# A change to a kernel

A Trainium2 kernel in raw Bass. Each change is traced through the code before it is run; then its result is given, and at the end why.

## The inputs

The reference program's inputs, by name, type and shape:

~~~text
x: float32 [16, 128, 256]
ctx_512: float32 [16, 128, 64]
L0_attn_conv_w: float32 [8192, 1, 4]
L0_attn_w_qkv: float32 [256, 8192]
L0_attn_w_z: float32 [256, 4096]
L0_attn_w_b: float32 [256, 32]
L0_attn_w_a: float32 [256, 32]
L0_attn_w_out: float32 [4096, 256]
L0_attn_dt_bias: float32 [32]
L0_attn_A_log: float32 [32]
L0_attn_norm_w: float32 [128]
L0_ffn_Wr: float32 [256, 7]
L0_ffn_br: float32 [7]
L0_ffn_gate_bias: float32 [7]
L0_ffn_Wup: float32 [7, 256, 256]
L0_ffn_bup: float32 [7, 256]
L0_ffn_Wgate: float32 [7, 256, 256]
L0_ffn_bgate: float32 [7, 256]
L0_ffn_Wdown: float32 [7, 256, 256]
L0_ffn_bdown: float32 [7, 256]
L0_ffn_Wsu: float32 [256, 256]
L0_ffn_bsu: float32 [256]
L0_ffn_Wsg: float32 [256, 256]
L0_ffn_bsg: float32 [256]
L0_ffn_Wsd: float32 [256, 256]
L0_ffn_bsd: float32 [256]
~~~

## The kernel

This version passes the check below. Parts that the changes do not touch are left out, as marked.

~~~python
import concourse.bass as bass
from concourse import mybir
from contextlib import ExitStack
B, S, H = 16, 128, 256
HV, HK = 32, 16
NSTEP = 4 * HK
LAG3, LAG4 = 9, 10
EARLY = 8
SLOTS = 10
RING = 12
NT = NSTEP + LAG4
NEG = -1.0e30
C_ONE, C_NW, C_M2, C_MQ, C_M1, C_PH, C_MH = 0, 1, 2, 3, 7, 9, 13
C_NK, C_R2, C_SK, C_NQ, C_RR, C_XS = 24, 212, 144, 48, 112, 128
# ... lines 15 to 29 left out
zeros u1 u1_sb t64 t64_sb tt64 tt64_sb u2 u2_sb tt128 tt128_sb
z_mm z_silu v_proj v_tap3 v_conv v_silu v_tr vv d_mm delta o_mm og og_sq og_mm og_row og_tr xs rr out_mm y_v0 y_v1 y_add
# ... lines 32 to 36 left out
FIRST_PE = "s0 s2 s1 n o2 o0 s3 s4 s5 w0 o1 s6 s7 w1 w2"
FIRST_ACT = "s0 s1 s2 o2 n s3 s4 s5 o1 w1 s6 s7"
FIRST_DVE = "s0 s1 s2 o0 s3 s4 s5 w0 o1 s6 w2 s7"
RAMP_PE = "s0 s1 s2 n S6 S7 W3 W4 V0 w0 W6 T0 W7 s3 s4 s5 W5 w2 V1 w1 T1"
RAMP_ACT = "s0 W3 S6 S7 s1 W7 s2 W5 n s3 w1 s4 s5"
RAMP_DVE = "s0 S6 s1 S7 W4 E0 s2 w0 Z W6 X0 s4 s3 s5 w2 E1 X1"
LAST_PE = "s0 s1 s2 S6 S7 W3 W4 n V0 w0 W7 W6 T0 s3 W5 s4 s5 w1 w2 V1 s6 T1 s7 w3 w4 v0 w6 w7 r0 t0 w5 r1 v1"
LAST_ACT = "s0 W3 S6 S7 s1 W7 s2 W5 s4 s3 w1 s5 n w3 s6 s7 w7 r0 w5"
LAST_DVE = "s0 Z s1 S7 S6 W4 E0 s2 W6 X0 s3 s5 s4 w0 w2 E1 X1 s6 s7 w4 A e0 w6 x0 r1 p0 p1 e1 p2"
PE_ORDER = ("s0 s1 s2 T1 ua0 ua1 w0 w1 n r0 ub0 s3 s4 s5 r3 ub1 r4 ga0 w3 w4 ga1 w2 s6 s7 gb0 gb1 r1 v0 da0 t0 w6 "
            "da1 db0 w7 w5 db1 v1")
ACT_ORDER = "r2 s0 s1 ua0 s2 w1 ua1 r0 ub0 r3 n s3 s4 ub1 w3 s5 ga0 ga1 gb0 gb1 s6 s7 w5 w7"
DVE_ORDER = ("s0 s1 X1 s2 ua0 w0 A H1 r2 ua1 s3 s5 s4 ub0 r4 ub1 w4 O2 s6 w2 ga0 ga1 gb0 gb1 r1 s7 e0 p0 O3 da0 p1 "
# ... lines 50 to 94 left out
def decoder_layer(nc, x, ctx_kv, conv_w, w_qkv, w_z, w_b, w_a, w_out, dt_bias, a_log, norm_w,
# ... lines 96 to 103 left out
    with st:
# ... lines 105 to 112 left out
        def at(t, off, dims, p0=0, pn=128):
            w = width[t.name]
            return bass.AP(t, p0 * w + off, [[w, pn]] + [list(d) for d in dims])
# ... lines 116 to 118 left out
        def ps(i, off=0, dims=((1, 512),), p0=0, pn=128):
            return at(PS[i], off, dims, p0, pn)
        sem = {k: st.enter_context(nc.semaphore("s_" + k)) for k in SEMS}
# ... lines 122 to 131 left out
        Y = sb("Y", B, H)
# ... lines 133 to 136 left out
        WO = sb("WO", 2, 256)
# ... lines 138 to 140 left out
        Q2 = sb("Q2", 2, 4, 128)
        SZ = sb("SZ", 2, 4, 2, 128)
# ... lines 143 to 148 left out
        CW = sb("CW", 64, 4)
        IDN = sb("IDN", 128)
        TRI = sb("TRI", 128)
        SM = sb("SM", 244)
# ... lines 153 to 175 left out
        one = at(SM, C_ONE, [[1, 1]])
        pr8 = range(8)
        def q(off, dims, p0=0, pn=128):
            return at(A1, off, dims, p0, pn)
        def kq_buf(n):
            return A2 if n < 8 and n % 2 else A1
        def z_half(m, i):
            return at(SZ, (m % 2) * 1024 + i * 512, [[1, 512]])
        def slot(n, off, dims, p0=0, pn=128):
            return at(BP, (n % SLOTS) * 2048 + off, dims, p0, pn)
# ... lines 186 to 192 stand in the diff
            return at(TTF, (u % 2) * 1024 + off, dims, p0, pn)
        def raw(e8, off=0, n=1024):
            return at(BP, 2048 * 4 + 1024 * (e8 % 2) + off, [[1, n]])
        def halves(e8, off, n):
            return at(BP, 2048 * (5 + e8 % 2) + off, [[1, n]])
        def x2_hi(g, off, n):
            return at(X2, (g % 2) * 2048 + off, [[1, n]])
# ... lines 200 to 207 left out
        def s_buf(idx, off, n):
            return at(SZ, (idx % 2) * 1024 + off, [[1, n]])
# ... lines 210 to 213 left out
        with nc.Block() as block:
            @block.sync
            def _(sp):
# ... lines 217 to 222 left out
                sp.dma_start(at(SM, C_NW, [[1, 1]]), norm_w.rearrange("(p o) -> p o", o=1)).then_inc(sem["ld_small"], 16)
                sp.dma_start(at(SM, C_DT, [[1, 32]]),
                             dt_bias.rearrange("(o n) -> o n", o=1).broadcast_to([128, 32])).then_inc(sem["ld_small"], 16)
                sp.dma_start(at(SM, C_AL, [[1, 32]]),
# ... lines 227 to 246 left out
                def load_wo(hk):
                    if hk:
                        sp.wait_ge(sem["out_mm"], 16 * hk)
                    sp.dma_start(at(WO, 0, [[256, 2], [1, 256]]),
# ... lines 251 to 396 left out
            def _(pool):
# ... lines 398 to 406 left out
                def x1_pow(g):
                    pool.wait_ge(sem["ln_x1"], 3 * g + 3)
                    pool.tensor_tensor(q(Q_RS + 4 * g, [[1, 4]]), q(Q_RS + 4 * g, [[1, 4]]), at(SM, C_MH, [[1, 4]]),
                                       ALU.pow).then_inc(sem["ln_pow"], 1)
                def y_add(k):
                    yo = at(Y, 4 * (k % 4) * 256, full)
                    pool.wait_ge(sem["y_v0"], 4 * k + 4)
                    pool.wait_ge(sem["y_v1"], 4 * k + 4)
                    pool.tensor_tensor(yo, yo, at(Q2, 0, full), ALU.add).then_inc(sem["y_add"], 1)
                def scale_wo(hk):
                    w = at(WO, 0, [[1, 512]])
                    pool.wait_ge(sem["ld_wo"], 16 * (hk + 1))
                    if hk == 0:
                        pool.wait_ge(sem["ld_small"], 96)
                    pool.tensor_scalar(w, w, at(SM, C_NW, [[1, 1]]), 1.0, ALU.mult, ALU.mult).then_inc(sem["wo_scaled"], 1)
                def decay(n):
# ... lines 423 to 428 left out
                    pool.tensor_tensor(ap3, ap3, at(HJ, 4 * g * 32 + 2 * hk, [[1, 2], [32, 4], [0, 128]]),
                                       ALU.add).then_inc(sem["dec"], 1)
# ... lines 431 to 434 left out
                def block_keys(b):
# ... lines 436 to 441 left out
                    for hf in range(2):
                        pool.tensor_tensor(at(KB, (b % 2) * 1024 + hf * 512, [[128, 4], [1, 128]]),
                                           at(X, 512 + (b % 2) * 256 + hf * 128, [[0, 4], [1, 128]]),
                                           q(Q_MK, [[1, 4], [0, 128]]), ALU.mult).then_inc(sem["kb"], 1)
# ... lines 446 to 450 left out
                pool.memset(at(SM, C_M2, [[1, 1]]), 1.0).then_inc(cst, 1)
                select(at(SM, C_M2, [[1, 1]]), [[0, 1]], -64, 1, 0.0, ALU.is_ge, 7)
# ... lines 453 to 455 left out
                pool.memset(at(SM, C_PH, [[1, 4]]), 0.5).then_inc(cst, 1)
                pool.memset(at(SM, C_MH, [[1, 8]]), -0.5).then_inc(cst, 1)
# ... lines 458 to 462 left out
                                           halves(e8, part * 1024, 512), ALU.subtract).then_inc(sem["raw_lo"], 1)
                split_lo("kq", W_KQ, 0)
                decay(0)
                for n in range(NT):
                    m, k = n - LAG3, n - LAG4
                    vn = m + 1
                    s1, s3, sv = n < NSTEP, 0 <= m < NSTEP, 0 <= vn < NSTEP
                    if n % 4 == 3 and EARLY <= n and n + 1 < NSTEP:
# ... lines 471 to 476 stand in the diff
                        split_lo("z", W_Z, m // 4 + 1)
                    if n < EARLY:
                        decay(n + 1)
                        if n in (2, 6):
                            split_lo("kq", W_KQ, n // 4 + 1)
                    if 0 < k < NSTEP and k % 4 == 0:
                        scale_wo(k // 4)
                    if EARLY - 1 <= n and n + 2 < NSTEP:
                        decay(n + 2)
                    if n == 5:
                        split_lo("v", W_V, 0)
                        split_lo("z", W_Z, 0)
                        scale_wo(0)
                    if m == NSTEP - 1:
# ... lines 491 to 503 stand in the diff
                        buf = kq_buf(n)
                        pool.wait_ge(sem["kq_silu"], n + 1)
                        if n:
                            pool.wait_ge(sem["nq_mm"], n)
                        if 0 <= k:
                            pool.wait_ge(sem["y_add"], k + 1)
                        pool.tensor_tensor(at(Q2, 0, full), at(buf, 0, full), at(buf, 0, full), ALU.mult).then_inc(sem["sq"], 1)
                    if n % 4 == 0 and 4 <= n <= NSTEP:
# ... lines 512 to 515 left out
                        pool.tensor_tensor(at(SM, C_SK + (j % 2) * 16, [[4, 4], [1, 4]]), at(SM, C_NK, [[4, 4], [1, 4]]),
                                           at(SM, C_PH, [[0, 4], [1, 4]]), ALU.pow).then_inc(sem["sk"], 1)
                    if NSTEP - 4 <= k < NSTEP - 2:
                        x1_pow(k % 4)
                    if m == NSTEP - 2:
# ... lines 521 to 531 left out
                        for c, half in ((3, 8), (4, 4)):
                            pool.wait_ge(sem["cc"], c)
                            pool.tensor_tensor(q(Q_MK, [[1, half]]), q(Q_MK, [[1, half]]), q(Q_MK + half, [[1, half]]),
                                               ALU.add).then_inc(sem["cc"], 1)
# ... lines 536 to 538 left out
                for kind, a, i in POOL_STEPS:
# ... lines 540 to 545 left out
                    elif kind == "r0":
                        for kt in range(2):
# ... lines 548 to 552 left out
                            pool.tensor_tensor(x2_lo(a, kt * 512, 512), at(Q2, kt * 512, [[1, 512]]),
                                               x2_hi(a, kt * 512, 512).bitcast(f32), ALU.subtract).then_inc(sem["x2_lo"], 1)
                    elif kind == "u":
# ... lines 556 to 558 left out
                        pool.tensor_tensor(u_buf(a, i * 512, 512), u_hi(a, i * 512, 512).bitcast(f32),
                                           u_lo(a, i * 512, 512).bitcast(f32), ALU.add).then_inc(sem["u"], 1)
                    elif kind == "x":
                        pool.wait_ge(sem["ln0"], 3 * a + 3)
                        pool.tensor_tensor(q(Q_RS2, [[1, 1]]), q(Q_RS2, [[1, 1]]), at(SM, C_MH, [[1, 1]]),
                                           ALU.pow).then_inc(sem["pow0"], 1)
                    elif kind == "f":
                        for b in (4 * a + 2 * i, 4 * a + 2 * i + 1):
                            rs = q(Q_RS2 + 50 + b % 4, [[1, 1]])
                            pool.wait_ge(sem["ln1"], 3 * b + 3)
                            pool.tensor_tensor(rs, rs, at(SM, C_MH, [[1, 1]]), ALU.pow).then_inc(sem["pow1"], 1)
            @block.scalar
            def _(act):
                def split_hi(name, off, j):
# ... lines 573 to 579 left out
                    act.activation(at(WH, off, [[1, 512]]), at(WR, off, [[1, 512]]), ACT.Copy).then_inc(sem["hi_" + name], 1)
                def kq_tap3(n):
# ... lines 582 to 587 left out
                    for i, tile in enumerate((HK + n // 4, n // 4)):
                        act.wait_ge(sem["kq_proj"], 2 * n + 1 + i)
                        act.activation(at(kq_buf(n), i * 512, [[1, 512]]), ps(i), ACT.Copy,
                                       scale=at(CW, tile * 4 + 3, [[1, 1]])).then_inc(sem["kq_tap3"], 1)
# ... lines 592 to 594 left out
                def v_tap3(n, i):
# ... lines 596 to 599 left out
                        act.wait_ge(sem["sq"], 7 + 1)
                    act.wait_ge(sem["v_proj"], 2 * n + 1 + i)
                    act.activation(at(A2, i * 512, [[1, 512]]), ps(i), ACT.Copy,
                                   scale=at(CW, (32 + 2 * (n // 4) + i) * 4 + 3, [[1, 1]])).then_inc(sem["v_tap3"], 1)
                def y_head(k):
                    act.wait_ge(sem["rr"], k + 1)
                    act.wait_ge(sem["nq_mm"], min(k + LAG4, NSTEP))
# ... lines 607 to 615 stand in the diff
                    act.wait_ge(sem["z_mm"], 2 * m + 1 + i)
                    act.activation(z_half(m, i), ps(4 + i), ACT.Silu).then_inc(sem["z_silu"], 1)
                def squares(m, i):
                    act.wait_ge(sem["og"], 2 * m + 1 + i)
                    act.wait_ge(sem["o_mm"], 2 * m + 1 + i)
                    act.activation(at(DL, i * 512, [[256, 2], [128, 2], [1, 128]]), by_batch(SZ, (m % 2) * 1024, i),
                                   ACT.Square).then_inc(sem["og_sq"], 1)
                def x1_T(b):
# ... lines 624 to 628 left out
                    act.activation(at(X, (b % 2) * 256, [[1, 256]]), ps(t_bank(b), 0, [[1, 256]]), ACT.Copy,
                                   scale=8.0 ** -0.5).then_inc(sem["x1_T"], 1)
                    if b >= 2:
                        act.wait_ge(sem["kb"], 2 * (b - 1))
                    act.activation(at(X, 512 + (b % 2) * 256, [[1, 256]]), ps(t_bank(b), 256, [[1, 256]]), ACT.Copy).then_inc(sem["x1_T"], 1)
                def split_raw_hi(e8):
# ... lines 635 to 639 left out
                    for part in range(2):
                        act.activation(halves(e8, part * 1024, 512).bitcast(f32r), raw(e8, part * 512, 512), ACT.Copy).then_inc(sem["raw_hi"], 1)
                def u2_copy(n):
# ... lines 643 to 645 left out
                    act.activation(at(U2, 0, [[1, 512]], 64, 64), ps(7, 0, [[1, 512]], 64, 64), ACT.Copy,
                                   scale=-1.0).then_inc(sem["u2_sb"], 1)
                for i in range(8):
                    act.wait_ge(sem["x_raw"], i + 1)
                    act.activation(at(XH, x_part(i), [[1, 512]]), at(BP, x_part(i), [[1, 512]]), ACT.Copy).then_inc(sem["x_hi"], 1)
                    if i == 3:
                        split_hi("kq", W_KQ, 0)
                for h in range(2):
                    e = at(SZ, 1024 + h * 512, [[1, 512]])
                    act.wait_ge(sem["ab"], 2 * h + 2)
                    act.activation(e, at(SZ, h * 512, [[1, 512]]), ACT.Abs).then_inc(sem["pos"], 1)
                    act.wait_ge(sem["pos"], h + 1)
                    act.activation(e, e, ACT.Exp, scale=-1.0).then_inc(sem["e_ab"], 1)
                act.activation(at(SM, C_AL, [[1, 32]]), at(SM, C_AL, [[1, 32]]), ACT.Exp).then_inc(sem["a_exp"], 1)
# ... lines 660 to 663 left out
                for h in range(2):
                    act.wait_ge(sem["ln_u"], h + 1)
                    act.activation(at(DL, h * 512, [[1, 512]]), at(X, h * 512, [[1, 512]]), ACT.Exp, scale=-1.0).then_inc(sem["inv_u"], 1)
                for n in range(NT):
                    m, k = n - LAG3, n - LAG4
                    vn, wn = m + 1, m + 2
                    s1, s3, s4, sv = n < NSTEP, 0 <= m < NSTEP, 0 <= k < NSTEP, 0 <= vn < NSTEP
# ... lines 671 to 674 left out
                    if sv:
                        act.wait_ge(sem["u1"], vn + 1)
                        for i in range(2):
                            act.activation(at(U1, 0, [[1, 256]], 32 + 64 * i, 32), ps(6 + i, 0, [[1, 256]], 32 + 64 * i, 32), ACT.Copy,
                                           scale=-1.0).then_inc(sem["u1_sb"], 1)
                    if s4:
# ... lines 681 to 683 left out
                        act.activation(at(RRW, 0, [[1, 128]]), ps(2, 0, [[1, 128]]), ACT.Copy).then_inc(sem["og_row"], 1)
# ... lines 685 to 687 left out
                    if sv:
                        act.wait_ge(sem["tt64"], vn + 1)
                        for i in range(2):
                            act.activation(tt(vn, 32 + 64 * i, [[128, 8], [1, 32]], 64 * i, 32),
                                           ps(6 + i, 0, [[32, 8], [1, 32]], 64 * i, 32), ACT.Copy).then_inc(sem["tt64_sb"], 1)
                    if sv:
                        act.wait_ge(sem["t64"], vn + 1)
                        act.activation(at(TA, 0, [[64, 8], [1, 32]], 32, 32), ps(6, 256, [[1, 256]], 32, 32),
                                       ACT.Copy).then_inc(sem["t64_sb"], 1)
                    if s3:
                        z_silu(m, 0)
                    if s3:
                        z_silu(m, 1)
# ... lines 701 to 717 left out
                    if sv:
                        u2_copy(vn)
                    if s3:
                        act.wait_ge(sem["tt128"], m + 1)
                        act.activation(tt(m, 64, [[128, 8], [1, 64]], 0, 64), ps(6, 0, [[64, 8], [1, 64]], 0, 64),
                                       ACT.Copy).then_inc(sem["tt128_sb"], 1)
                    if not s1 and sv and vn % 4 == 3 and vn + 1 < NSTEP:
# ... lines 725 to 738 stand in the diff
                    if EARLY <= n and n % 2 == 0 and n + 1 < NSTEP:
                        decay_exp(n + 1)
                        if n + 2 < NSTEP:
                            decay_exp(n + 2)
                    if sv:
                        act.wait_ge(sem["v_conv"], 6 * vn + 6)
                        act.activation(at(A2, 0, full), at(A2, 0, full), ACT.Silu).then_inc(sem["v_silu"], 1)
                    if s3:
                        if s4:
                            act.wait_ge(sem["og_mm"], k + 1)
                        for i in range(2):
                            act.wait_ge(sem["d_mm"], 2 * m + 1 + i)
                            act.activation(at(DL, i * 512, [[1, 512]]), ps(4 + i), ACT.Copy).then_inc(sem["delta"], 1)
                    if EARLY <= n and n + 1 < NSTEP:
                        kq_tap3(n + 1)
                    if sv:
# ... lines 755 to 757 left out
                        for b in range(4):
                            act.wait_ge(sem["v_tr"], 2 * vn + 1 + b // 2)
                            act.activation(at(VV, b * 256, [[1, 256]]), ps(4 + b // 2, (b % 2) * 256, [[1, 256]]), ACT.Copy,
                                           scale=at(SM, C_SK + (vn % 8) * 4 + b, [[1, 1]])).then_inc(sem["vv"], 1)
# ... lines 762 to 765 left out
                    if m in (NSTEP - 3, NSTEP - 2):
                        act.wait_ge(sem["ld_ctx"], 16)
                        act.wait_ge(sem["o_mm"], 2 * (NSTEP - 5) + 2)
                        for g in range(2 * (m - NSTEP + 3), 2 * (m - NSTEP + 3) + 2):
                            act.activation(at(CX, 8 * g, [[32, 128], [1, 8]]), at(TI, 0, [[8, 128], [1, 8]]),
                                           ACT.Copy).then_inc(sem["ctx_rep"], 1)
                for kind, a, i in ACT_STEPS:
                    if kind == "o":
                        y_head(a + 1 - i)
# ... lines 775 to 782 left out
                    elif kind == "w" and i % 2:
# ... lines 784 to 786 left out
                        act.activation(at(WT, i * 512, [[1, 512]]), ps(w_bank(a, i)), ACT.Copy).then_inc(sem["wt_act"], 1)
                    elif kind == "n":
                        x1_T(a)
                    elif kind == "r0":
                        for kt in range(2):
# ... lines 792 to 795 left out
                            act.activation(at(Q2, kt * 512, [[1, 512]]), ps(2 + kt), ACT.Copy).then_inc(sem["x2_T"], 1)
                            if a >= 2:
                                act.wait_ge(sem["up"], 16 * (a - 1))
                            act.activation(x2_hi(a, kt * 512, 512), ps(2 + kt), ACT.Copy).then_inc(sem["x2_hi"], 1)
# ... lines 800 to 802 left out
                    elif kind == "r3":
# ... lines 804 to 806 left out
                        act.activation(at(U2, 0, [[1, 512]], 0, 8), ps(2, 0, [[1, 512]], 0, 8), ACT.Copy).then_inc(sem["p_T"], 1)
# ... lines 808 to 823 left out
            def _(dve):
                def tap(name, n, buf, tiles, s):
                    for i, tile in enumerate(tiles):
# ... lines 827 to 831 left out
                        dve.scalar_tensor_tensor(acc, ps(i, 0, [[128, 4], [1, 128 - s]]), at(CW, tile * 4 + 3 - s, [[1, 1]]), acc,
                                                 ALU.mult, ALU.add).then_inc(sem[name + "_conv"], 1)
# ... lines 834 to 838 left out
                def inverse(j):
# ... lines 840 to 844 left out
                    dve.scalar_tensor_tensor(at(TI, 1, [[66, 16]]), at(X, 1, [[66, 16]]), -1.0, at(RK, 0, [[2, 16]]), ALU.mult,
                                             ALU.mult).then_inc(inv, 1)
# ... lines 847 to 849 left out
                    dve.tensor_tensor(at(TI, 1, [[66, 16]]), at(TI, 1, [[66, 16]]), at(RK, 1, [[2, 16]]), ALU.mult).then_inc(inv, 1)
# ... lines 851 to 854 left out
                    for s in (2, 4, 8):
                        nb, blk = 16 // s, 66 * s
                        mid = ([s * s, nb * s], [1, s], [s, s])
                        for it in range(min(nb, s)):
# ... lines 859 to 865 left out
                            dve.tensor_tensor(at(TM, o, dims[0]), at(X, xo, dims[1]), at(TI, to, dims[2]), ALU.mult).then_inc(inv, 1)
# ... lines 867 to 869 left out
                        dve.tensor_reduce(at(UT, 0, [[1, nb * s * s]]), at(TM, 0, mid), AX.X, ALU.add,
# ... lines 871 to 873 left out
                        for it in range(min(nb, s)):
# ... lines 875 to 881 left out
                            dve.tensor_tensor(at(TM, o, dims[0]), at(TI, xo, dims[1]), at(UT, to, dims[2]), ALU.mult).then_inc(inv, 1)
# ... lines 883 to 885 left out
                        dve.tensor_reduce(at(TI, s, [[blk, nb], [32, s], [1, s]]), at(TM, 0, mid),
                                          AX.X, ALU.add, negate=True).then_inc(inv, 1)
                        done += 1
                        yield 100 + nb * s * s * s
                    for q4 in range(4):
                        k0, kn = 4 * q4, 16 - 4 * q4
                        dve.wait_ge(inv, done)
                        dve.tensor_tensor(at(TM, 0, [[16 * kn, 4], [16, kn], [1, 16]]), at(X, k0 * 32 + 16, [[0, 4], [32, kn], [1, 16]]),
                                          at(TI, k0 * 32 + k0, [[32, 4], [1, kn], [0, 16]]), ALU.mult).then_inc(inv, 1)
# ... lines 895 to 897 left out
                        dve.tensor_reduce(at(UT, k0, [[1, 4], [16, 16]]), at(TM, 0, [[16 * kn, 4], [1, 16], [16, kn]]), AX.X,
                                          ALU.add).then_inc(inv, 1)
                        done += 1
                        yield 100 + 64 * kn
                    for q4 in range(4):
                        i0, kn = 4 * q4, 4 * q4 + 4
                        dve.wait_ge(inv, done)
                        dve.tensor_tensor(at(TM, 0, [[16 * kn, 4], [16, kn], [1, 16]]),
                                          at(TI, 16 * 32 + 16 + i0, [[1, 4], [32, kn], [0, 16]]),
                                          at(UT, 0, [[0, 4], [16, kn], [1, 16]]), ALU.mult).then_inc(inv, 1)
# ... lines 908 to 910 left out
                        dve.tensor_reduce(at(TI, 16 + i0, [[1, 4], [32, 16]]), at(TM, 0, [[16 * kn, 4], [1, 16], [16, kn]]), AX.X,
                                          ALU.add, negate=True).then_inc(inv, 1)
# ... lines 913 to 916 left out
                def pump(room):
                    nonlocal spare
                    spare = min(spare, 0.0) + room * rate
                    while spare > 0 and under_way:
                        cost = next(under_way[0], 0)
                        if cost == 0:
                            under_way.pop(0)
                        spare -= cost
                def norm_x1(g):
# ... lines 926 to 936 left out
                    dve.tensor_scalar(q(Q_RS + 4 * g, [[1, 4]]), q(Q_AG + 8 * g + 1, [[2, 4]]), 1e-5, None,
                                      ALU.add).then_inc(sem["ln_x1"], 1)
                def apply_x1(g):
                    dve.wait_ge(sem["ln_pow"], g + 1)
                    for b in range(4 * g, 4 * g + 4):
                        dve.tensor_scalar(y_row(b), y_row(b), q(Q_AG + 2 * b, [[1, 1]]), q(Q_RS + b, [[1, 1]]),
                                          ALU.subtract, ALU.mult).then_inc(sem["x1"], 1)
                def norm_stats(b, stats, aggr, rs, ln):
# ... lines 945 to 948 left out
                    dve.tensor_scalar(q(rs, [[1, 1]]), q(aggr + 1, [[1, 1]]), 1e-5, None, ALU.add).then_inc(ln, 1)
                def norm_apply(b, aggr, rs, done, power):
                    dve.wait_ge(power, b + 1)
                    dve.tensor_scalar(y_row(b), y_row(b), q(aggr, [[1, 1]]), q(rs, [[1, 1]]), ALU.subtract,
                                      ALU.mult).then_inc(done, 1)
# ... lines 954 to 966 left out
                for half in range(2):
# ... lines 968 to 970 left out
                    dve.tensor_scalar(at(SZ, half * 512, [[64, 8], [1, 32]]), ps(4 + half, 0, [[64, 8], [1, 32]]), -1.0, None,
                                      ALU.mult).then_inc(sem["ab"], 1)
                    dve.tensor_tensor(at(SZ, half * 512 + 32, [[64, 8], [1, 32]]), ps(4 + half, 32, [[64, 8], [1, 32]]),
                                      at(SM, C_DT, [[0, 8], [1, 32]]), ALU.add).then_inc(sem["ab"], 1)
                for h in range(2):
                    dve.wait_ge(sem["e_ab"], h + 1)
                    dve.tensor_scalar(half_ap(TM, 0, h), half_ap(SZ, 1024, h), 1.0, None, ALU.add).then_inc(sem["u_ab"], 1)
# ... lines 978 to 981 left out
                def softplus(h):
                    e, u, lnu, rec, ab = (half_ap(SZ, 1024, h), half_ap(TM, 0, h), half_ap(X, 0, h), half_ap(DL, 0, h),
                                          half_ap(SZ, 0, h))
                    dve.wait_ge(sem["ln_u"], h + 1)
                    dve.tensor_scalar(u, u, -1.0, None, ALU.add).then_inc(spl, 1)
# ... lines 987 to 990 left out
                    dve.tensor_tensor(e, e, rec, ALU.mult).then_inc(spl, 1)
                    dve.wait_ge(spl, 6 * h + 3)
                    dve.tensor_tensor(e, e, lnu, ALU.add).then_inc(spl, 1)
                    dve.wait_ge(spl, 6 * h + 4)
                    dve.scalar_tensor_tensor(ab, ab, 0.0, e, ALU.max, ALU.add).then_inc(spl, 1)
# ... lines 996 to 998 left out
                    dve.scalar_tensor_tensor(at(TM, h * 512, [[32, 8], [1, 32]]), at(SZ, h * 512 + 32, [[64, 8], [1, 32]]), -1.0,
                                             at(SM, C_AL, [[0, 8], [1, 32]]), ALU.mult, ALU.mult).then_inc(spl, 1)
                def decay_base(h):
# ... lines 1002 to 1004 left out
                    dve.scalar_tensor_tensor(at(HJ, h * 256, [[32, 8], [1, 32]]), at(TM, h * 512 + 256, [[32, 8], [1, 32]]), -1.0,
                                             at(SZ, h * 512, [[64, 8], [1, 32]]), ALU.mult, ALU.subtract).then_inc(sem["hj"], 1)
# ... lines 1007 to 1010 left out
                def products(n, h):
# ... lines 1012 to 1015 left out
                    for v in range(2):
                        dve.tensor_tensor(slot(n, h * 1024 + v * 256, [[512, 2], [128, 2], [1, 128]]),
                                          ps(2 + h, 0, [[256, 2], [128, 2], [1, 128]]),
                                          at(EB, (n % 3) * 1024 + v * 512 + h * 256, [[128, 2], [0, 2], [1, 128]]),
                                          ALU.mult).then_inc(sem["bp"], 1)
                def y_head(k):
                    dve.wait_ge(sem["rr"], k + 1)
                    if k >= 4:
# ... lines 1024 to 1032 stand in the diff
                    dve.wait_ge(sem["o_mm"], 2 * m + 1 + i)
                    dve.tensor_tensor(z, z, ps(6 + i, 0, [[256, 2], [1, 256]]), ALU.mult).then_inc(sem["og"], 1)
                def mean_squares(k):
                    dve.wait_ge(sem["og_tr"], k + 1)
                    dve.wait_ge(sem["nq"], k // 4 + 1)
                    if k:
                        dve.wait_ge(sem["rr"], k)
                    dve.scalar_tensor_tensor(at(SM, C_XS, [[2, 4], [1, 2]]), ps(2, 128, [[32, 4], [1, 2]]), 1.0 / 128,
                                             at(SM, C_NQ + (k % RING) * 4, [[1, 4], [0, 2]]), ALU.mult,
                                             ALU.add).then_inc(sem["xs"], 1)
                def norm_rows(n):
# ... lines 1044 to 1048 left out
                    else:
                        dve.wait_ge(sem["nq_row"], n)
                        dve.tensor_tensor(at(NQR, 0, [[1, 128]]), at(NQR, 0, [[1, 128]]), ps(3, 0, [[1, 128]]),
                                          ALU.add).then_inc(sem["nq_row"], 1)
                def norm_sums(j):
# ... lines 1054 to 1056 left out
                    dve.tensor_scalar(at(SM, C_NK, [[4, 4], [1, 4]]), ps(3, 132, [[1, 4], [32, 4]]), 1e-6, None,
                                      ALU.add).then_inc(sem["nk"], 1)
                    dve.tensor_scalar(at(SM, C_NQ + (j % 3) * 16, [[4, 4], [1, 4]]), ps(3, 128, [[1, 4], [32, 4]]), 1e-6, 128e-6,
                                      ALU.add, ALU.mult).then_inc(sem["nq"], 1)
# ... lines 1061 to 1063 left out
                    dve.reciprocal(at(SM, C_R2, [[2, 16], [1, 2]]), at(SM, C_NK, [[1, 16], [0, 2]])).then_inc(sem["r2"], 1)
                    dve.wait_ge(sem["r2"], j + 1)
                    dve.transpose(at(RK, 0, [[1, 32]]), at(SM, C_R2, [[1, 32]])).then_inc(sem["rk"], 1)
                for n in range(NT):
                    m, k = n - LAG3, n - LAG4
                    vn = m + 1
                    s1, s3, s4, sv = n < NSTEP, 0 <= m < NSTEP, 0 <= k < NSTEP, 0 <= vn < NSTEP
                    rate = 1 if s1 else 2
                    if s1 and (n > EARLY or n == 0):
                        kq_tap(n, 2)
                    if s1:
                        if n > EARLY or n == 0:
                            kq_tap(n, 3)
                        if n == 0:
                            softplus(1)
                    if 1 <= n <= NSTEP:
# ... lines 1080 to 1089 stand in the diff
                        under_way.append(inverse(n // 4 - 1))
                    if sv:
                        v_tap(vn, 2)
                    if n < EARLY:
                        for s in (1, 2, 3):
                            kq_tap(n + 1, s)
                    if s1:
# ... lines 1097 to 1103 left out
                    pump(500)
                    if n % 4 == 3:
                        pump(50000)
                    if s4 and k < NSTEP - 2:
                        y_head(k)
                    pump(2000)
# ... lines 1110 to 1128 left out
                def top(f, c):
# ... lines 1130 to 1134 left out
                    dve.tensor_tensor(r(Q_T), r(Q_T), q(Q_W8, [[0, 4], [1, 7]]), ALU.mult).then_inc(rt, 1)
# ... lines 1136 to 1140 left out
                    dve.scalar_tensor_tensor(r(Q_BG), r(f), NEG, r(Q_BG), ALU.mult, ALU.add).then_inc(rt, 1)
                for kind, a, i in DVE_STEPS:
                    if kind == "o" and i == 0:
                        apply_x1(1)
                        y_head(a - 1)
                        norm_x1(2)
                    elif kind == "o" and i == 1:
                        y_head(a)
# ... lines 1149 to 1166 left out
                    elif kind == "x":
# ... lines 1168 to 1171 left out
                        dve.tensor_tensor(q(Q_XO + 128 * i, [[32, 4], [8, 4], [1, 8]]), ps(4, 0, [[32, 4], [128, 4], [1, 8]]),
                                          q(rc, [[4, 4], [1, 4], [0, 8]]), ALU.mult).then_inc(att, 1)
                        if i:
                            dve.wait_ge(att, 5 * a + 4)
                            dve.tensor_tensor(y_row(a), y_row(a), q(Q_XO, [[1, 256]]), ALU.add).then_inc(att, 1)
# ... lines 1177 to 1180 left out
                    elif kind == "r1":
                        c = 22 * a
                        dve.wait_ge(sem["gate_mm"], a + 1)
                        dve.tensor_tensor(r(Q_G), ps(1, 0, [[8, 4], [1, 7]]), q(Q_BR, [[0, 4], [1, 7]]), ALU.add).then_inc(rt, 1)
                        dve.wait_ge(rt, c + 1)
                        dve.tensor_tensor(r(Q_BG), r(Q_G), q(Q_GB, [[0, 4], [1, 7]]), ALU.add).then_inc(rt, 1)
# ... lines 1187 to 1192 left out
                    elif kind == "p2":
                        c = 22 * a
                        dve.wait_ge(rt, c + 14)
                        dve.tensor_tensor(r(Q_F1), r(Q_F1), r(Q_F2), ALU.add).then_inc(rt, 1)
                        dve.wait_ge(rt, c + 15)
                        dve.tensor_scalar(r(Q_F1), r(Q_F1), -NEG, NEG, ALU.mult, ALU.add).then_inc(rt, 1)
                        dve.wait_ge(rt, c + 16)
                        dve.tensor_tensor(r(Q_G), r(Q_G), r(Q_F1), ALU.add).then_inc(rt, 1)
# ... lines 1201 to 1204 left out
                    elif kind == "r2":
                        c = 22 * a + 19
                        dve.wait_ge(sem["route_exp"], a + 1)
                        dve.tensor_reduce(q(Q_S, [[1, 4]]), r(Q_T), AX.X, ALU.add).then_inc(rt, 1)
# ... lines 1209 to 1211 left out
                        dve.tensor_tensor(r(Q_P + 32 * (a % 2)), r(Q_T), rb(Q_S), ALU.mult).then_inc(rt, 1)
                    elif kind == "r4":
                        for j in range(2):
                            yo = at(Y, (4 * a + 2 * j) * 256, [[1, 512]])
                            dve.wait_ge(sem["bias_mm"], 2 * a + j + 1)
                            dve.wait_ge(sem["x2_T"], 2 * a + 2)
                            dve.tensor_tensor(yo, yo, ps(2 + j), ALU.add).then_inc(sem["y_bias"], 1)
                    elif kind == "u":
                        dve.wait_ge(sem["u_hi"], 2 * a + i + 1)
                        dve.scalar_tensor_tensor(u_lo(a, i * 512, 512), ps(i), q(Q_BUP + 8 * i + a % 8, [[1, 1]]),
                                                 u_hi(a, i * 512, 512).bitcast(f32), ALU.add, ALU.subtract).then_inc(sem["u_lo"], 1)
                    elif kind == "g":
# ... lines 1224 to 1226 left out
                        dve.tensor_tensor(s_ap, s_ap, u_buf(a, i * 512, 512), ALU.mult).then_inc(sem["glu"], 1)
                    elif kind == "d":
# ... lines 1229 to 1233 left out
                        for b in range(2):
                            yo = y_row(4 * g + 2 * i + b)
                            if e8:
                                dve.wait_ge(sem["y_exp"], 4 * (a - 1) + 2 * i + b + 1)
                            dve.scalar_tensor_tensor(yo, ps(i, b * 256, [[1, 256]]),
                                                     q(Q_P + 32 * (g % 2) + 8 * (2 * i + b) + e8, [[1, 1]]), yo, ALU.mult,
                                                     ALU.add).then_inc(sem["y_exp"], 1)
# ... lines 1241 to 1248 left out
            def _(pe):
# ... lines 1250 to 1275 left out
                def norms(n):
# ... lines 1277 to 1280 left out
                    for half in range(2):
                        for b in range(4):
                            t = pe.matmul(ps(3, 0, [[1, 128]], 32 * b, 32), at(PICK, 31 - n % 4 - 4 * (1 - half), [[1, 32]]),
                                          at(Q2, half * 512 + b * 128, [[1, 128]]), start=(half == 0), stop=(half == 1))
# ... lines 1285 to 1297 left out
                def og_sums_tr(k):
                    pe.wait_ge(sem["og_row"], k + 1)
                    if k:
                        pe.wait_ge(sem["xs"], k)
                    pe.transpose(ps(2, 128, [[1, 128]]), at(RRW, 0, [[1, 128]]), idn).then_inc(sem["og_tr"], 1)
                free = {0: (sem["v_conv"], 6 * NSTEP - 1), 1: (sem["v_conv"], 6 * NSTEP),
                        2: (sem["xs"], NSTEP), 3: (sem["bias_T"], 1), 4: (sem["delta"], 2 * NSTEP - 1),
# ... lines 1305 to 1346 left out
                    proj(4 + v, W_Z + 128 * v, m % 4).then_inc(sem["z_mm"], 1)
                def v_proj(n, i):
                    if n % 4 == 0 and i == 0:
                        pe.wait_ge(sem["lo_v"], n // 4 + 1)
                    if n + LAG3 - 1 < NSTEP:
                        pe.wait_ge(sem["kq_conv"], 6 * (n + LAG3 - 1) + 5 + i)
# ... lines 1353 to 1381 stand in the diff
                def u2(n, pr):
                    return pe.matmul(ps(7, pr * 64, [[1, 64]], 64, 64), slot(n, pr * 256 + 64, [[1, 64]], 0, 64),
                                     at(TA, pr * 64, [[1, 64]], 0, 64), start=True, stop=True)
                def deltas(m, i):
                    if i == 0:
# ... lines 1387 to 1393 stand in the diff
                        t = pe.matmul(ps(4 + i, j * 128, [[1, 128]]), tt(m, pr * 128, [[1, 128]]), at(VV, pr * 128, [[1, 128]]),
                                      start=True, stop=True)
                    t.then_inc(sem["d_mm"], 1)
                def outputs(m, i):
                    pe.wait_ge(sem["delta"], 2 * m + 1 + i)
# ... lines 1399 to 1405 stand in the diff
                        pr = 4 * i + j
                        t = pe.matmul(ps(6 + i, (j % 2) * 256 + (j // 2) * 128, [[1, 128]]), at(DL, pr * 128, [[1, 128]]),
                                      slot(m, pr * 256 + 128, [[1, 128]]), start=True, stop=True)
                    t.then_inc(sem["o_mm"], 1)
                decay_sums(0)
                for n in range(NT):
                    m, k = n - LAG3, n - LAG4
                    vn = m + 1
                    s1, s3, s4, sv = n < NSTEP, 0 <= m < NSTEP, 0 <= k < NSTEP, 0 <= vn < NSTEP
                    if s3:
                        z_proj(m, 0)
                    if sv:
                        pe.wait_ge(sem["ld_ta"], 48 * (vn + 1))
                        if m >= 1:
                            pe.wait_ge(sem["og"], 2 * m)
# ... lines 1421 to 1430 left out
                    if s4:
# ... lines 1432 to 1434 left out
                    if s4:
# ... lines 1436 to 1447 left out
                                              tt(vn, pr * 128 + r0, [[1, 32]], r0, 32), start=True, stop=True)
                        t.then_inc(sem["tt64"], 1)
                        v_proj(vn, 0)
                    if n % 4 == 0 and 4 <= n <= NSTEP:
                        norms_tr(n // 4 - 1)
                    if sv:
# ... lines 1454 to 1459 stand in the diff
                    if s3:
                        pe.wait_ge(sem["u2_sb"], m + 1)
                    for pr in pr8:
                        if s3:
                            t = tt128(m, pr)
                            if pr == 7:
# ... lines 1466 to 1470 left out
                    if s1:
                        buf = kq_buf(n)
                        pe.wait_ge(sem["kq_silu"], n + 1)
                        for b in range(4):
                            if n and b % 2 == 0:
                                pe.wait_ge(sem["bp"], 4 * (n - 1) + 2 + b)
                            if s4 and b == 0:
                                pe.wait_ge(sem["xs"], k + 1)
                            if n and b == 2:
                                pe.wait_ge(sem["nq_row"], n)
                                if n % 4 == 0:
                                    pe.wait_ge(sem["nq"], n // 4)
                            t = pe.matmul(ps(2 + b // 2, (b % 2) * 256, [[1, 256]]), at(buf, b * 128, [[1, 128]]),
                                          at(buf, b * 128, [[512, 2], [1, 128]]), start=True, stop=True)
# ... lines 1485 to 1491 stand in the diff
                        deltas(m, 1)
                    if n >= EARLY:
                        kq_proj(n + 1)
                    if sv:
                        pe.wait_ge(sem["v_silu"], vn + 1)
                        for b in range(4):
# ... lines 1498 to 1509 left out
                        outputs(m, 1)
                    if m == NSTEP - 2:
                        pe.wait_ge(sem["ld_c"], 144)
                        pe.wait_ge(sem["nq"], HK)
                        for c in range(4):
                            t = pe.transpose(ps(3, c * 8, [[1, 8]]), at(TM, 256 + 128 * c, [[1, 128]], 0, 8), at(IDN, 0, [[1, 8]], 0, 8))
# ... lines 1516 to 1522 stand in the diff
                            pe.wait_ge(sem["kb"], 2 * a + 2)
                        if i % 3 == 0:
                            for j in range(i, min(i + 3, 8)):
                                pe.wait_ge(*free[s_bank(a, j)])
                        pe.matmul(ps(s_bank(a, i)), at(X, (a % 2) * 256 + (i // 4) * 128, [[1, 128]], row, 32),
                                  at(KB, (a % 2) * 1024 + (i // 4) * 512, [[1, 512]], row, 32),
# ... lines 1529 to 1564 left out
                    elif kind == "r1":
                        pe.wait_ge(sem["x2_T"], 2 * a + 2)
                        pe.wait_ge(*free[1])
                        for b in range(4):
                            for kt in range(2):
                                t = pe.matmul(ps(1, b * 8, [[1, 7]]), at(Q2, kt * 512 + b * 128, [[1, 128]]),
# ... lines 1571 to 1637 left out
~~~

## The check

Each version is built for the chip and then run in the instruction-level simulator with its race detector on. The run must end, and the outputs must be finite and agree with the reference within bounds. A version can fail by a data race, a semaphore race, a deadlock, NaN or inf, wrong values, a read of memory that it has not written, or a refusal by the build. The simulator fills memory that was never written with NaN and refuses most reads of bytes that still belong to an earlier tile.

## Change 1, to the kernel above

~~~diff
--- before.py
+++ after.py
@@ -186,7 +186,9 @@
         def by_batch(t, off, i):
             return at(t, off + i * 256, [[128, 2], [512, 2], [1, 128]])
         def o_bank(k, b, v):
-            return 6 + v if k >= NSTEP - 2 else 4 + v + b // 2 * 2
+            return 6 + v if k >= NSTEP - 2 else 4 + 2 * v + b // 2
+        def o_count(k, b, v):
+            return 4 * k + (b // 2 * 2 + v if k >= NSTEP - 2 else 2 * v + b // 2) + 1
         def y_row(b):
             return at(Y, b * 256, [[1, 256]])
         def tt(u, off, dims, p0=0, pn=128):
@@ -471,6 +473,13 @@
                         split_lo("kq", W_KQ, n // 4 + 1)
                     for e8 in SPLITS.get(n, ()):
                         split_raw_lo(e8)
+                    if 0 <= k < NSTEP:
+                        pool.wait_ge(sem["xs"], k + 1)
+                        if k:
+                            pool.wait_ge(sem["y_v0"], 4 * k)
+                            pool.wait_ge(sem["y_v1"], 4 * k)
+                        pool.tensor_tensor(at(SM, C_RR, [[1, 8]]), at(SM, C_XS, [[1, 8]]), at(SM, C_MH, [[1, 8]]),
+                                           ALU.pow).then_inc(sem["rr"], 1)
                     if sv and vn % 4 == 3 and vn + 1 < NSTEP:
                         split_lo("v", W_V, vn // 4 + 1)
                     if s3 and m % 4 == 3 and m + 1 < NSTEP:
@@ -491,13 +500,6 @@
                         pool.wait_ge(sem["ld_ctx"], 16)
                         pool.tensor_copy(at(EB, 0, [[9, 128], [1, 8]]), at(TI, 0, [[8, 128], [1, 8]])).then_inc(sem["cc"], 1)
                         block_keys(0)
-                    if 0 <= k < NSTEP:
-                        pool.wait_ge(sem["xs"], k + 1)
-                        if k:
-                            pool.wait_ge(sem["y_v0"], 4 * k)
-                            pool.wait_ge(sem["y_v1"], 4 * k)
-                        pool.tensor_tensor(at(SM, C_RR, [[1, 8]]), at(SM, C_XS, [[1, 8]]), at(SM, C_MH, [[1, 8]]),
-                                           ALU.pow).then_inc(sem["rr"], 1)
                     if 0 <= k < NSTEP - 2:
                         y_add(k)
                     if s1:
@@ -607,9 +609,9 @@
                     if k:
                         act.wait_ge(sem["y_add"], k)
                     for b in range(4):
-                        act.wait_ge(sem["out_mm"], 4 * k + b // 2 * 2 + 2)
-                        act.activation(at(Q2, b * 256, [[1, 256]]), ps(o_bank(k, b, 1), b % 2 * 256, [[1, 256]]), ACT.Copy,
-                                       scale=at(SM, C_RR + 2 * b + 1, [[1, 1]])).then_inc(sem["y_v1"], 1)
+                        act.wait_ge(sem["out_mm"], o_count(k, b, 0))
+                        act.activation(at(Q2, b * 256, [[1, 256]]), ps(o_bank(k, b, 0), b % 2 * 256, [[1, 256]]), ACT.Copy,
+                                       scale=at(SM, C_RR + 2 * b, [[1, 1]])).then_inc(sem["y_v0"], 1)
                 def z_silu(m, i):
                     if i == 0 and m >= 2:
                         act.wait_ge(sem["out_mm"], 4 * (m - 2) + 4)
@@ -725,14 +727,14 @@
                         split_hi("v", W_V, vn // 4 + 1)
                     if not s1 and s3 and m % 4 == 3 and m + 1 < NSTEP:
                         split_hi("z", W_Z, m // 4 + 1)
+                    if s4 and k < NSTEP - 2:
+                        y_head(k)
                     for e8 in SPLITS.get(n, ()):
                         split_raw_hi(e8)
                     if n == 0:
                         decay_exp(0)
                     if n < EARLY:
                         decay_exp(n + 1)
-                    if s4 and k < NSTEP - 2:
-                        y_head(k)
                     if 0 <= wn < NSTEP and wn % 4 == 0:
                         act.wait_ge(sem["inv"], INV_OPS * (wn // 4 + 1))
                         act.activation(at(TM, 0, [[1, 32], [32, 32]]), at(TI, 0, [[32, 32], [1, 32]]), ACT.Copy).then_inc(sem["tn"], 1)
@@ -1024,9 +1026,9 @@
                         dve.wait_ge(sem["y_add"], k - 3)
                     for b in range(4):
                         yo = y_row(4 * (k % 4) + b)
-                        dve.wait_ge(sem["out_mm"], 4 * k + b // 2 * 2 + 1)
-                        dve.scalar_tensor_tensor(yo, ps(o_bank(k, b, 0), b % 2 * 256, [[1, 256]]), at(SM, C_RR + 2 * b, [[1, 1]]), yo,
-                                                 ALU.mult, ALU.add).then_inc(sem["y_v0"], 1)
+                        dve.wait_ge(sem["out_mm"], o_count(k, b, 1))
+                        dve.scalar_tensor_tensor(yo, ps(o_bank(k, b, 1), b % 2 * 256, [[1, 256]]), at(SM, C_RR + 2 * b + 1, [[1, 1]]),
+                                                 yo, ALU.mult, ALU.add).then_inc(sem["y_v1"], 1)
                 def gate(m, i):
                     z = at(SZ, (m % 2) * 1024 + i * 256, [[512, 2], [1, 256]])
                     dve.wait_ge(sem["z_silu"], 2 * m + 2)
@@ -1080,10 +1082,10 @@
                         norm_rows(n - 1)
                     if n % 4 == 0 and 4 <= n <= NSTEP:
                         norm_sums(n // 4 - 1)
-                    pump(2500)
+                    pump(800)
                     if s4:
                         mean_squares(k)
-                    pump(1560)
+                    pump(3260)
                     if sv:
                         v_tap(vn, 1)
                     if n % 4 == 0 and 4 <= n <= NSTEP:
@@ -1353,29 +1355,22 @@
                     else:
                         pe.wait_ge(sem["v_conv"], 6 * (n - 1) + 5 + i)
                     proj(i, W_V + 128 * i, n % 4).then_inc(sem["v_proj"], 1)
-                def out_proj(k):
-                    if k % 4 == 0:
+                def out_proj(k, v, i):
+                    if k % 4 == 0 and v == 0 and i == 0:
                         pe.wait_ge(sem["wo_scaled"], k // 4 + 1)
-                    pe.wait_ge(sem["og"], 2 * k + 2)
+                    pe.wait_ge(sem["og"], 2 * k + 1 + i)
                     if k >= NSTEP - 2:
                         pe.wait_ge(sem["og"], 2 * NSTEP)
-                        pe.wait_ge(sem["y_v0"], 4 * k)
-                        pe.wait_ge(sem["y_v1"], 4 * k)
-                    for i in range(2):
-                        if k >= NSTEP - 2 and i:
-                            pe.wait_ge(sem["y_v0"], 4 * k + 2)
-                            pe.wait_ge(sem["y_v1"], 4 * k + 2)
-                        elif k < NSTEP - 2 and i:
-                            pe.wait_ge(sem["tt128_sb"], k + 2)
-                            pe.wait_ge(sem["u2_sb"], k + 3)
-                        elif k < NSTEP - 2:
-                            pe.wait_ge(sem["z_silu"], 2 * (k + 1) + 2)
-                        for v in range(2):
-                            for b in (2 * i, 2 * i + 1):
-                                t = pe.matmul(ps(o_bank(k, b, v), b % 2 * 256, [[1, 256]]),
-                                              at(SZ, (k % 2) * 1024 + v * 512 + b * 128, [[1, 128]]),
-                                              at(WO, v * 256, [[1, 256]]), start=True, stop=True)
-                            t.then_inc(sem["out_mm"], 1)
+                        pe.wait_ge(sem["y_v1" if v else "y_v0"], 4 * k + 2 * i)
+                    elif v:
+                        pe.wait_ge(sem["tt128_sb"], k + 2)
+                        pe.wait_ge(sem["u2_sb"], k + 3)
+                    else:
+                        pe.wait_ge(sem["z_silu"], 2 * (k + 1) + 1 + i)
+                    for b in (2 * i, 2 * i + 1):
+                        t = pe.matmul(ps(o_bank(k, b, v), b % 2 * 256, [[1, 256]]), at(SZ, (k % 2) * 1024 + v * 512 + b * 128, [[1, 128]]),
+                                      at(WO, v * 256, [[1, 256]]), start=True, stop=True)
+                    t.then_inc(sem["out_mm"], 1)
                 def tt128(m, pr):
                     return pe.matmul(ps(6, pr * 64, [[1, 64]], 0, 64), at(U2, pr * 64, [[1, 64]], 64, 64),
                                      tt(m, pr * 128 + 64, [[1, 64]], 64, 64), start=True, stop=True)
@@ -1387,7 +1382,7 @@
                         pe.wait_ge(sem["tt128_sb"], m + 1)
                     pe.wait_ge(sem["z_silu"], 2 * m + 1 + i)
                     if 0 < m < NSTEP - 1:
-                        pe.wait_ge(sem["y_v1" if i else "y_v0"], 4 * (m - 1) + 2)
+                        pe.wait_ge(sem["y_v0"], 4 * (m - 1) + 2 + 2 * i)
                     pe.wait_ge(sem["vv"], 4 * m + 2 + 2 * i)
                     for j in range(4):
                         pr = 4 * i + j
@@ -1399,7 +1394,7 @@
                     if m == NSTEP - 1 and i == 0:
                         pe.wait_ge(sem["tt128_sb"], m + 1)
                     elif 0 < m < NSTEP - 1:
-                        pe.wait_ge(sem["y_v1" if i else "y_v0"], 4 * (m - 1) + 4)
+                        pe.wait_ge(sem["y_v1"], 4 * (m - 1) + 2 + 2 * i)
                     elif m == 0 and i:
                         pe.wait_ge(sem["u2_sb"], m + 2)
                     for j in range(4):
@@ -1454,6 +1449,9 @@
                         v_proj(vn, 1)
                     if m == NSTEP - 1:
                         x1_tr(0)
+                    if s4 and k < NSTEP - 2:
+                        out_proj(k, 0, 0)
+                        out_proj(k, 0, 1)
                     if sv:
                         pe.wait_ge(sem["t64_sb"], vn + 1)
                         pe.wait_ge(sem["tt64_sb"], 2 * vn + 2)
@@ -1485,7 +1483,8 @@
                             if b % 2:
                                 t.then_inc(sem["kq_mm"], 1)
                     if s4 and k < NSTEP - 2:
-                        out_proj(k)
+                        out_proj(k, 1, 0)
+                        out_proj(k, 1, 1)
                     if s3:
                         deltas(m, 0)
                     if s3:
@@ -1516,7 +1515,8 @@
                         t.then_inc(sem["bias_tr"], 1)
                 for kind, a, i in PE_STEPS:
                     if kind == "o" and i:
-                        out_proj(a + 1 - i)
+                        for j in range(4):
+                            out_proj(a + 1 - i, j % 2, j // 2)
                     elif kind == "s":
                         row = 32 * (i % 4)
                         if i == 0:
~~~

### Trace

1. The diff, hunk by hunk.
 - `o_bank`: main-loop banks become 4+2v+b//2, so v=0 uses banks 4,5 and v=1 uses banks 6,7. `o_count` is new.
 - Pool: the `rr` block moves up, to just after the `split_raw_lo` loop.
 - Scalar `y_head`: now v=0, RR column 2b, increments `y_v0`, writes Q2.
 - Scalar loop: the `y_head(k)` call moves above `split_raw_hi`, `decay_exp(0)` and the `n < EARLY` exponent.
 - Vector `y_head`: now v=1, RR column 2b+1, increments `y_v1`, writes Y.
 - Vector pumps: 2500/1560 become 800/3260.
 - PE `out_proj(k, v, i)`: split into four calls, with waits per part.
 - `deltas` and `outputs`: waits on `y_v0` and `y_v1` with 2+2i.
 - PE loop: v=0 parts are issued after `v_proj(vn, 1)`, v=1 parts after the kq products. The tail calls `out_proj(.., j % 2, j // 2)`.

2. Does `o_count` match the order of increments? In the main loop PE issues (v0,i0),(v0,i1),(v1,i0),(v1,i1). For k=0 the counts are 1,2,3,4, and `2 * v + b // 2` + 1 gives 1,2,3,4. For k=61 they are 245 to 248. In the tail, j=0..3 gives (v0,i0),(v1,i0),(v0,i1),(v1,i1), and `b // 2 * 2 + v` + 1 gives 1,2,3,4. Each step still makes four increments, so `16 * hk` in `load_wo` and `4 * (m - 2) + 4` in `z_silu` keep their meaning.

3. Is the stationary operand ready at `og` >= 2k+1+i? `gate(m, i)` writes `(m % 2) * 1024 + i * 256, [[512, 2], [1, 256]]`, which is both v halves of batches 2i and 2i+1. `out_proj(k, v, i)` reads v*512 + b*128 for those two batches only. It closes. WO is waited for on the first of the four calls, and the other three follow on the same queue.

4. Banks 4 and 5 for v=0. With m=k+1, `pe.wait_ge(sem["z_silu"], 2 * (k + 1) + 1 + i)` holds bank 4+i until the scalar read of `ps(4 + i)` is over. `deltas(m, i)` then overwrites bank 4+i after `y_v0` >= 4(m-1)+2+2i. For m=1, i=0 that is 2, the scalar reads of b=0,1 from bank 4; for i=1 it is 4, the reads from bank 5. Scalar reads bank 4 while PE writes bank 5, so no bank × quadrant is shared, which is the Trainium skill's PSUM collision rule.

5. Banks 6 and 7 for v=1. `tt128_sb` >= k+2 and `u2_sb` >= k+3 are waited for before the write, both copied by scalar ahead of the new `y_head` place. `outputs(m, i)` waits `y_v1` >= 4(m-1)+2+2i, the vector reads of bank 6+i. At k=61, m=62, vn=63, `u2_sb` reaches 64. It closes.

6. The change of layout at k=62: bank 6 last held k=61's v=1, read by vector under `y_v1`, yet v=0 now waits only for `y_v0` >= 248. Is that read ordered? `pe.wait_ge(sem["og"], 2 * NSTEP)` needs gate 63 on vector, in the trip after `y_head(61)`. The Trainium skill states vector as strict FIFO, so the read precedes. Bank 7 keeps its reader. For i=1, `4 * k + 2` covers b=0,1. Closed.

7. Values: XS is laid out [4][2] and RR likewise, so v=0 takes 2b and v=1 takes 2b+1. Q2 plus Y gives the same sum in `y_add`. Q2 is guarded by `nq_mm` >= min(k+10, 64) and `y_add` >= k. The RR overwrite still waits both `y_v0` and `y_v1` at 4k.

8. Wait cycles in an ordinary trip, n=20, k=10. Scalar `y_head(10)` needs `rr` 11 and `out_mm` 41, 42. Pool `rr` needs `xs` 11 and the previous trip's y counts. PE v=0 parts need `z_silu`, which scalar issues before `y_head`. The call of `og_sums_tr` is left out, but the printed kq loop waits `xs` in the same trip, so its transpose is ahead of that loop. `scale_wo` follows `rr` on Pool; whether the transpose also precedes the v=0 parts is not printed. The changed pump amounts move inverse work on vector; the `pump(50000)` at n%4==3 still drains it. No cycle is printed here.

9. Trips with an entry in `SPLITS`. Pool order after the change:
 `for e8 in SPLITS.get(n, ()): split_raw_lo(e8)`, then `if 0 <= k < NSTEP:` ... `.then_inc(sem["rr"], 1)`.
 Scalar order after the change:
 `if s4 and k < NSTEP - 2: y_head(k)`, then `for e8 in SPLITS.get(n, ()): split_raw_hi(e8)`.
 `y_head(k)` begins with `act.wait_ge(sem["rr"], k + 1)`. `split_raw_lo` subtracts `halves(e8, part * 1024, 512)`, and those bytes are written by `split_raw_hi`, which increments `raw_hi`. Pool's own wait line is left out, but the read needs that write of the same e8 in the same trip.
 So Pool is held for `raw_hi`; scalar has not reached it, being held for `rr`; Pool issues `rr` only afterwards. Before the change, scalar did `split_raw_hi` first and then `y_head`, so Pool's order was harmless.

10. Does a key of `SPLITS` fall where `y_head` runs in the loop, 10 <= n <= 71? The table is left out. `raw` occupies BP slot 4 and `halves` slots 5 and 6. Slot 4 is last filled by n=54 and read by `outputs(54)` at n=63; slot 5 is freed at n=64, slot 6 at n=65. The split data must survive to the tail, and keys before about 64 would overwrite products that are still to be read. Keys can lie in 64 to 73. Those from 64 to 71 close the cycle of step 9; only 72 and 73 escape, since there `y_head` is in the tail steps. Splitting as soon as the slots free makes a key below 72 likely.

11. Could anything break the cycle at, say, n=67, k=57? `rr` >= 58 has no other producer, and scalar runs its stream in order. `raw_hi` has only the scalar producer. Pool cannot pass a wait. Nothing printed breaks it.

12. Weighing: banks, counts, operands and the transition at k=62 close. The fault left is the pair of moves in steps 9 and 10: `y_head` placed before `split_raw_hi` on scalar, while `rr` stays behind `split_raw_lo` on Pool. With a key below 72 it stops on every schedule; the reservation is the unprinted table. The forecast is a deadlock late in the main loop, between Pool and scalar.

Verdict before the run: it deadlocks (chance of passing: 27 in 100).

### Result

The version deadlocked.

~~~text
DeadlockException: Deadlock detected!
simulate(): machine quiescent with 7 timeline(s) still parked — deadlock:
  Core 0: ACT waits for PL, PL waits for ACT.
  Core 0: ACT is stuck at I-7896 (EventSemaphore, just before kernel.py:613): s_rr (Sem201) is 58 and must be >= 59. PL I-2976 (TensorTensor, kernel.py:481) would add 1, but comes 3 instructions after I-2970, where PL is stuck; 5 more instructions would add to it.
  Core 0: PL is stuck at I-2970 (TensorTensor, kernel.py:464): s_raw_hi (Sem118) is 0 and must be >= 1. ACT I-7907 (Activation, kernel.py:643) would add 1, but comes 7 instructions after I-7896, where ACT is stuck; 15 more instructions would add to it.
  Core 0: SP is stuck at I-1513 (DMACopy, kernel.py:294): s_d_mm (Sem192) is 118 and must be >= 120. PE I-28782 (Matmult, kernel.py:1389) would add 1, but comes 4 instructions after I-28778, where PE is stuck; 9 more instructions would add to it.
  Core 0: DVE is stuck at I-14768 (EventSemaphore, just before kernel.py:1030): s_rr (Sem201) is 58 and must be >= 59. PL I-2976 (TensorTensor, kernel.py:481) would add 1, but comes 3 instructions after I-2970, where PL is stuck; 5 more instructions would add to it.
  Core 0: PE is stuck at I-28778 (EventSemaphore, just before kernel.py:1389): s_y_v0 (Sem203) is 232 and must be >= 234. ACT I-7898 (Activation, kernel.py:613) would add 1, but comes 2 instructions after I-7896, where ACT is stuck; 23 more instructions would add to it.
~~~

## Trying a fix

Step 9 found it. At k=58, n=68, ACT at I-7896 needs `s_rr` 59 from PL, while PL at I-2970 needs `s_raw_hi` 1 from ACT. Putting Pool's `rr` block ahead of `split_raw_lo` breaks the cycle and keeps both early; lowering ACT's `y_head` would not.

~~~diff
--- before.py
+++ after.py
@@ -472,6 +472,4 @@
                     if n % 4 == 3 and EARLY <= n and n + 1 < NSTEP:
                         split_lo("kq", W_KQ, n // 4 + 1)
-                    for e8 in SPLITS.get(n, ()):
-                        split_raw_lo(e8)
                     if 0 <= k < NSTEP:
                         pool.wait_ge(sem["xs"], k + 1)
@@ -481,4 +479,6 @@
                         pool.tensor_tensor(at(SM, C_RR, [[1, 8]]), at(SM, C_XS, [[1, 8]]), at(SM, C_MH, [[1, 8]]),
                                            ALU.pow).then_inc(sem["rr"], 1)
+                    for e8 in SPLITS.get(n, ()):
+                        split_raw_lo(e8)
                     if sv and vn % 4 == 3 and vn + 1 < NSTEP:
                         split_lo("v", W_V, vn // 4 + 1)
~~~

Pool now issues `rr` before it waits for `raw_hi`, so `y_head(58)` can finish and scalar reaches `split_raw_hi`; Pool then follows. The `rr` waits concern `xs` of this trip and y counts of the trip before, neither visibly dependent on `raw_lo`. No count or space changes. The risk is a left-out wait on the DMA side, or a fault in trips 69 to 73 or the tail that the stop hid. A pass is likelier than not. Chance of passing: 83 in 100.

The patched version deadlocked.

~~~text
DeadlockException: Deadlock detected!
simulate(): machine quiescent with 14 timeline(s) still parked — deadlock:
  Core 0: PE waits for PL, PL waits for ACT, ACT waits for PE.
  Core 0: PE is stuck at I-29059 (EventSemaphore, just before kernel.py:1371): s_wo_scaled (Sem154) is 15 and must be >= 16. PL I-3010 (TensorScalarPtr, kernel.py:423) would add 1, but comes 4 instructions after I-3002, where PL is stuck.
  Core 0: PL is stuck at I-3002 (TensorTensor, kernel.py:464): s_raw_hi (Sem118) is 6 and must be >= 7. ACT I-8041 (Activation, kernel.py:643) would add 1, but
~~~

### A second try, on top of the first

The first fault is gone: `rr` no longer waits behind `split_raw_lo`. A cycle that it hid now shows, in n=70, k=60; the message is cut in its Pool line. PE's `out_proj(60, 0, 0)` needs `s_wo_scaled` 16, from Pool's `scale_wo(15)`. Pool is held before it in `split_raw_lo`, at `s_raw_hi` 7, from scalar's `split_raw_hi`, which stands after `y_head(60)` and the PE results it needs. The early v=0 parts set this off. Moving scalar's loop above `y_head` would still leave it behind `tt128`, which PE issues after those parts. So `split_raw_lo` has to follow `scale_wo` as well. For k >= 62 `y_head` runs after the loop, and `rr` of k=63 awaits it; there `split_raw_lo` keeps its old place before `rr`.

~~~diff
--- before.py
+++ after.py
@@ -472,4 +472,6 @@
                     if n % 4 == 3 and EARLY <= n and n + 1 < NSTEP:
                         split_lo("kq", W_KQ, n // 4 + 1)
+                    for e8 in SPLITS.get(n, ()) if k >= NSTEP - 2 else ():
+                        split_raw_lo(e8)
                     if 0 <= k < NSTEP:
                         pool.wait_ge(sem["xs"], k + 1)
@@ -479,6 +481,4 @@
                         pool.tensor_tensor(at(SM, C_RR, [[1, 8]]), at(SM, C_XS, [[1, 8]]), at(SM, C_MH, [[1, 8]]),
                                            ALU.pow).then_inc(sem["rr"], 1)
-                    for e8 in SPLITS.get(n, ()):
-                        split_raw_lo(e8)
                     if sv and vn % 4 == 3 and vn + 1 < NSTEP:
                         split_lo("v", W_V, vn // 4 + 1)
@@ -491,4 +491,6 @@
                     if 0 < k < NSTEP and k % 4 == 0:
                         scale_wo(k // 4)
+                    for e8 in SPLITS.get(n, ()) if k < NSTEP - 2 else ():
+                        split_raw_lo(e8)
                     if EARLY - 1 <= n and n + 2 < NSTEP:
                         decay(n + 2)
~~~

Pool now issues `rr` and `scale_wo(15)` before it needs `raw_hi`, so PE, scalar and then Pool can advance. Each key still runs its loop once, so the counts stand. `scale_wo(15)` waits for `ld_wo`, whose load needs only `out_mm` 240 from trip 69, unless a left-out wait on `raw_lo` precedes it in the queue. The tail remains untried, with its new bank readers, and a race there is the main reservation. Chance of passing: 80 in 100.

The patched version passed the check.

The run confirms that both cycles are gone with the final order of `rr`, `scale_wo` and `split_raw_lo`; the patched version was not run on a chip. It cures the fault and keeps every move of change 1. It gives up the early start of `split_raw_lo` before k=62. The separate branch for k >= 62 was not tested alone, so its need is not proven. That `split_raw_lo` has to follow `scale_wo` is too strong: a `split_raw_hi` ahead of `u2_copy` may be another way out, but it was not tried and rests on left-out lines.

## Why change 1 failed

The deciding rule, from code and messages: in-order streams must not each wait for a later instruction of another. Before the change the scalar engine ran `split_raw_hi` before `y_head`, so Pool's order was harmless.

The second fault is the same rule over three streams. A part that is issued early brings its own waits forward: the v=0 call of `out_proj` took the wait for `wo_scaled` with it, ahead of `tt128`. Before the change `out_proj` stood after `tt128`, so scalar's `split_raw_hi` depended on no PE instruction behind that wait, and Pool could hold `scale_wo` back behind `split_raw_lo`.

A chip would hang too: the Trainium skill names unsatisfiable semaphore waits as a cause of hangs (not run).

The trace in hindsight. Step 9 decided the first stop, with the right pair of engines, semaphores and calls. It rested on Pool's left-out wait for `raw_hi`, and step 10 on the left-out `SPLITS` table; the first message settles both, inside the 64 to 71 of step 10. One reason in step 10 does not hold: the second message has Pool at the fourth pair of `raw_hi` counts in n=70, and `halves` has only two buffers, so the split data of the first keys cannot all stay there until the tail.

Step 12 is too narrow: the pair of moves in steps 9 and 10 was not the only fault left. Step 8 named `scale_wo` but took n=20, a trip in which k is no multiple of 4, and did not set its place behind `split_raw_lo` against the early v=0 parts. The second run stopped there. Its open question, whether the transpose precedes the v=0 parts, stopped nothing, as the patched version passes with those PE calls in place.

One detail of step 6 is false, though its conclusion holds: bank 6 did not last hold k=61's v=1, since `outputs(62)` and `outputs(63)` write `ps(6 + i)` after it, and the wait for `og` at `2 * NSTEP` covers their reads by `gate` as well. The bank and count closures of steps 2 to 5 and 7 agree with the printed code, and the patched version keeps those lines.

To carry over. When a call that waits on another engine is moved earlier in its stream, list what it now precedes and check whether the producer's stream waits for any of that before its increment. Follow the chain through a third stream, and do this for each wait that the call carries. Include branches that run in only a few trips, such as the `SPLITS` ones here, and trips in which two such branches meet, such as `SPLITS` with `k % 4 == 0`.
